# A change to a kernel

A Trainium2 kernel in raw Bass. Each change is traced through the code before it is run; then its result is given, and at the end why.

## The inputs

From the reference program:

~~~python
kernel_name = 'mk_gps_d1_gnn_r8_3eda02'
~~~

The reference program's inputs, by name, type and shape:

~~~text
x: float32 [6250, 256]
src: int32 [200000]
dst: int32 [200000]
L0_gnn_W: float32 [256, 256]
L0_gnn_att_src: float32 [8, 32]
L0_gnn_att_dst: float32 [8, 32]
L0_gnn_bias: float32 [256]
L0_mix_Wqkv: float32 [768, 256]
L0_mix_bqkv: float32 [768]
L0_mix_Wproj: float32 [256, 256]
L0_mix_bproj: float32 [256]
L0_mix_temperature: float32 [1, 8, 1, 1]
L0_ffn_gate_w: float32 [256, 16]
L0_ffn_gate_b: float32 [16]
L0_ffn_w1: float32 [16, 256, 512]
L0_ffn_b1: float32 [16, 512]
L0_ffn_w2: float32 [16, 512, 256]
L0_ffn_b2: float32 [16, 256]
L0_ffn_gamma: float32 [256]
L0_ffn_beta: float32 [256]
~~~

## The kernel

This version passes the check below. Parts that the changes do not touch are left out, as marked.

~~~python
from contextlib import ExitStack
import concourse.bass as bass
from concourse import mybir
F32 = mybir.dt.float32
BF16 = mybir.dt.bfloat16
I32 = mybir.dt.int32
U32 = mybir.dt.uint32
ALU = mybir.AluOpType
ACT = mybir.ActivationFunctionType
AXX = mybir.AxisListType.X
RMAX = bass.bass_isa.ReduceOp.max
P = 128
N = 6250
E = 200000
D = 256
H = 8
C = D // H
T = 50
NFULL = N // P
NREST = N - NFULL * P
BLOCKS = -(-N // P)
TILES_PER_CHUNK = 4
CHUNK = TILES_PER_CHUNK * P
CHUNKS = 392
STEPS = CHUNKS + BLOCKS - 1
ROW = D + H
V1 = C + 1
DIAGS = C // 2 + 1
HALF = H // 2
FEAT = (DIAGS - 1) * C
FCH = FEAT // P
WRAP = C + DIAGS - 1
NEXP, FF = 16, 512
SLOT_ROWS = 2 * P
SLOT_TILES = (2 * N - NEXP) // SLOT_ROWS + NEXP
EXP_TILES = -(-N // SLOT_ROWS) + 1
SPARE = NEXP * EXP_TILES
WR = 4
YR = 8
assert SLOT_TILES % WR == 0
LN_EPS = 1e-5
NORM_EPS = 1e-12
TINY = 1e-37
A_COEF, B_COEF, C_COEF = 0.5, 1.0, 1.0
SCALE = float(C) ** 0.25
SLOPE = 0.2
PAD_DST = 1 << 20
R = 4
OCT = 8
GT4 = 4
GW = GT4 * P
GROUPS_Q = -(-T // GT4)
SPAN = 2 * OCT
# ... lines 54 to 59 stand in the diff
assert CHUNKS * CHUNK >= E and CHUNKS == OCT * (T - 1)
def wait(eng, sem, value):
    if isinstance(value, int) and value <= 0:
        return
    eng.wait_ge(sem, value)
def pairs(eng, count, body):
    body(0, 0)
    body(1, 1)
    with eng.Fori(1, count // 2) as i:
        body(i * 2, 0)
        body(i * 2 + 1, 1)
def ring(eng, count, slots, body):
    for j in range(slots):
        body(j, j)
    with eng.Fori(1, count // slots) as i:
        for j in range(slots):
            body(i * slots + j, j)
def ring_peeled(eng, count, slots, body):
    ring(eng, count - slots, slots, body)
    for j in range(slots):
        body(count - slots + j, j)
def moments(dve, mv, st):
    m, v = mv[:, :, 0], mv[:, :, 1]
    dve.tensor_tensor(m, st[:, :, 1], st[:, :, 4], ALU.subtract)
    dve.tensor_tensor(st[:, :, 0], st[:, :, 2], st[:, :, 5], ALU.add)
    dve.drain()
    dve.tensor_tensor(v, m, m, ALU.mult)
    dve.drain()
    dve.tensor_scalar(v, v, 0.25, None, ALU.mult)
    dve.tensor_tensor(m, st[:, :, 1], st[:, :, 4], ALU.add)
    dve.drain()
    dve.scalar_tensor_tensor(out=v, in0=st[:, :, 0], scalar=1.0 / D, in1=v, op0=ALU.mult, op1=ALU.add)
    dve.tensor_scalar(m, m, 0.5, None, ALU.mult)
    dve.drain()
def bcast_rows(ap, n):
    return ap.unsqueeze(0).broadcast_to([P, n])
def gps_layer(nc, x, src, dst, gnn_W, att_src, att_dst, gnn_bias, Wqkv, bqkv, Wproj, bproj, temperature,
              gate_w, gate_b, w1, b1, w2, b2, gamma, beta, out):
    top = ExitStack()
    def sb(name, shape, dt=F32, ctx=None):
        return (ctx or top).enter_context(nc.sbuf_tensor(name, shape, dt))
    def ps(name, shape, ctx):
        return ctx.enter_context(nc.psum_tensor(name, shape, F32))
    def sem(name, ctx=None):
        return (ctx or top).enter_context(nc.semaphore(name))
    with top:
        node_rows = nc.dram_tensor("node_rows", (T * P, ROW), F32).ap()
        qn_dram = nc.dram_tensor("qn_dram", (TQ * P, D), F32).ap()
        src_pad = nc.dram_tensor("src_pad", (CHUNKS, CHUNK), I32).ap()
        dst_pad = nc.dram_tensor("dst_pad", (CHUNKS, CHUNK), I32).ap()
        slot_x = nc.dram_tensor("slot_x", ((SPARE + 1) * SLOT_ROWS, D), F32).ap()
        slot_y = nc.dram_tensor("slot_y", (SLOT_TILES * SLOT_ROWS, D), F32).ap()
        b1_cols = nc.dram_tensor("b1_cols", (NEXP, P, FF // P), F32).ap()
        resid = sb("resid", [P, T, D])
        ident = sb("ident", [P, P])
        iota_row = sb("iota_row", [P, P])
        iota_col = sb("iota_col", [P, 1])
        ones = sb("ones", [P, P])
        valid = sb("valid", [P, T])
        iota_bf = sb("iota_bf", [P, P], BF16)
        ident_bf = sb("ident_bf", [P, P], BF16)
        adm_parts = sb("adm_parts", [P, T, 3, 2 * H], BF16)
        b_gnn = sb("b_gnn", [P, D])
        acc = sb("acc", [P, T, ROW])
        early = ExitStack()
        wp_t = sb("wp_t", [P, 2, D], ctx=early)
        b_proj = sb("b_proj", [P, D], ctx=early)
        mix_w = sb("mix_w", [P, FCH, H, C], ctx=early)
        w_far = sb("w_far", [P, 2, P], ctx=early)
        w_lin = sb("w_lin", [P, 2, P], ctx=early)
        w_gram = sb("w_gram", [P, 2, P], ctx=early)
        k_col = sb("k_col", [P, 2], ctx=early)
        v_col = sb("v_col", [P, 2], ctx=early)
        c_col = sb("c_col", [P, 1], ctx=early)
        sel_sum = sb("sel_sum", [P, FEAT], ctx=early)
        sel_far = sb("sel_far", [P, P], ctx=early)
        head_ones = sb("head_ones", [P, P], ctx=early)
        W_Q = D + 2 * H
        HT = FEAT // 2
        GK = HT + 1
# ... lines 140 to 158 left out
        with ExitStack() as c:
# ... lines 160 to 206 left out
            def _(sp):
# ... lines 208 to 241 left out
            def _(pool):
                pool.memset(ident[:], 0.0)
# ... lines 244 to 248 left out
                pool.affine_select(out=ident[:], in_=ident[:], compare_op=ALU.not_equal, fill=1.0, base=0,
# ... lines 250 to 256 left out
            def _(dve):
# ... lines 258 to 270 left out
                dve.tensor_copy(ident_bf[:], ident[:])
                for half in range(2):
                    dve.tensor_reduce(once[:, half * C:(half + 1) * C], ident[:].rearrange("p (j i) -> p i j", i=C), AXX, ALU.add)
# ... lines 274 to 279 left out
                dve.tensor_tensor(sel_sum[:].rearrange("p (d i) -> p d i", i=C), once[:, 0:C].unsqueeze(1).broadcast_to([P, DIAGS - 1, C]),
                                  bass.AP(base.tensor, base.offset, [[base.ap[0][0], P], [1, DIAGS - 1], [1, C]]), ALU.add).then_inc(sel_built, 1)
                id4 = ident[:].rearrange("p (j a b) -> p j a b", j=HALF, a=2)
# ... lines 283 to 306 left out
            def _(pe):
                pe.wait_ge(ident_ready, 1)
                pe.wait_ge(sel_built, 1)
                for m in range(FCH):
                    mm = pe.transpose(p_meet[:, m * C:(m + 1) * C], sel_sum[0:C, m * P:(m + 1) * P], ident[0:C, 0:C])
                mm.then_inc(meet_turned, 1)
                pe.wait_ge(w_in, 5 * 16)
                for n, (a, _) in enumerate(turns):
                    if n >= 2:
                        pe.wait_ge(copied, n - 1)
                    pe.transpose(pt[n % 2][:, 0:P], a, ident[:]).then_inc(turned, 1)
                n = len(turns)
                pe.wait_ge(copied, n - 1)
                pe.transpose(pt[n % 2][:, 0:NEXP * FF // P], b1_raw[:], ident[0:NEXP * FF // P, 0:NEXP * FF // P]).then_inc(turned, 1)
# ... lines 321 to 328 left out
            def _(act):
                for n, (_, b) in enumerate(turns):
# ... lines 331 to 345 left out
        with ExitStack() as c:
            xn = [sb(f"xn{i}", [P, D], ctx=c) for i in range(2)]
            xt = [sb(f"xt{i}", [P, 2, P], ctx=c) for i in range(2)]
            row = [sb(f"row{i}", [P, ROW], ctx=c) for i in range(2)]
# ... lines 350 to 398 left out
            def _(act):
# ... lines 400 to 406 left out
                def body(t, s):
                    act.wait_ge(projected, t + 1)
                    wait(act, row_out[s], (t - s) * 8)
                    act.copy(row[s][:], p_row[:, 0:ROW])
                    act.copy(a_s[:, bass.ds(t, 1), :], p_row[:, D:D + H].unsqueeze(1))
                    act.copy(adm[:, bass.ds(t, 1), 0:H], p_row[:, ROW:ROW + H].unsqueeze(1)).then_inc(row_ready, 1)
# ... lines 413 to 436 left out
            def _(pe):
# ... lines 438 to 442 left out
                def turn(t, s):
                    pe.wait_ge(xn_ready, t + 1)
                    wait(pe, xt_ready, t)
                    pe.transpose(p_t[:, 0:P], xn[s][:, 0:P], ident[:])
                    pe.transpose(p_t[:, P:D], xn[s][:, P:D], ident[:]).then_inc(xt_in_psum, 1)
# ... lines 448 to 474 left out
                for g, bank in enumerate((p_row, p_qk)):
                    for m in range(FCH):
                        pe.transpose(bank[:, m * P:(m + 1) * P], main_sb[g][:, m * P:(m + 1) * P], ident[:])
                for m in range(FCH):
                    mm = pe.transpose(p_v[:, m * P:(m + 1) * P], tg_sb[m // 2][:, (m % 2) * P:(m % 2 + 1) * P], ident[:])
# ... lines 480 to 488 left out
            def _(dve):
# ... lines 490 to 555 left out
            def _(pool):
# ... lines 557 to 570 left out
            def _(sp):
# ... lines 572 to 580 left out
        with ExitStack() as c:
# ... lines 582 to 618 left out
            def _(sp):
                sp.dma_start(fd[:], dst_pad[:, 0:1].rearrange("c a -> a c"), allow_slow_non_contiguous=True).then_inc(first_in, 16)
            @block.gpsimd
            def _(pool):
# ... lines 623 to 629 left out
            def _(dve):
# ... lines 631 to 684 left out
            def _(pe):
# ... lines 686 to 688 left out
                for g in range(G4):
                    for bank, col in ((p_b, bcol), (p_slot, slotcol), (p_need, needcol)):
                        mm = pe.matmul(bank[0:1, g * P:(g + 1) * P], col[:, g:g + 1], ident[:], start=True, stop=True)
                mm.then_inc(b_turned, 1)
                for g in range(G4):
# ... lines 694 to 696 left out
                    for u in range(TILES_PER_CHUNK):
                        mm = pe.transpose(p_d[:, u * P:(u + 1) * P], d3[:, u, :], ident[:])
# ... lines 699 to 701 left out
        with ExitStack() as c:
            idx = [sb(f"idx{i}", [P, TC], I32, ctx=c) for i in range(R)]
            rows_g = sb("rows_g", [P, R, TC, ROW], ctx=c)
            msg = [sb(f"msg{i}", [P, TC, ROW], ctx=c) for i in range(2)]
# ... lines 706 to 716 left out
            p_m = [ps(f"p_m{i}", [P, 512], c) for i in range(2)]
            p_scr = [ps(f"p_scr{i}", [P, GW], c) for i in range(SCR)]
            p_y = ps("p_y", [P, GW], c)
# ... lines 720 to 779 left out
            def p_e(j):
                return p_m[j % 2][:, 512 - TC * 2 * H:512]
# ... lines 782 to 784 left out
            def _(pool):
                def last_use(ch):
                    return pool.value_load(first_row[0:1, bass.ds(ch - (R - 1), 1)], min_val=1, max_val=STEPS)
                def body(ch, j, done):
                    if done is not None:
# ... lines 790 to 802 left out
            def _(sp):
# ... lines 804 to 820 left out
            def _(act):
# ... lines 822 to 870 left out
                def body(s, k, n, last):
# ... lines 872 to 875 left out
                    act.activation(msg[j % 2][:, :, D:ROW], lg[j % 2][:], ACT.Exp).then_inc(weight_ready, 1)
                    widen(s + 1, j + 1)
                    if n is not None:
# ... lines 879 to 885 left out
            def _(dve):
# ... lines 887 to 894 left out
                def accumulate(s, j, b):
                    a = acc[:, bass.ds(b, 1), :].rearrange("p a f -> p (a f)")
                    dve.wait_ge(msg_summed, s + 1)
                    dve.tensor_tensor(a, a, p_m[j % 2][:, 0:ROW], ALU.add).then_inc(acc_added, 1)
# ... lines 899 to 911 left out
                def scale_y(n, g):
                    dve.wait_ge(y_summed, n * 2 + (g + 1))
                    dve.scalar_tensor_tensor(out=y_t[g][:], in0=p_y[:], scalar=v_col[:, g:g + 1], in1=r_norm[g][:],
                                             op0=ALU.add, op1=ALU.mult).then_inc(y_scaled, 1)
                def query(k, n, last):
                    if last is not None and k == 0:
# ... lines 918 to 920 left out
                    if n is None:
# ... lines 922 to 934 left out
                def body(s, k, n, last):
# ... lines 936 to 944 left out
                    dve.tensor_tensor(l[:], g3[:, :, D:ROW], pe3[:, :, 0:H], ALU.add)
# ... lines 946 to 954 left out
                    dve.tensor_tensor(m4, g3[:, :, 0:D].rearrange("p u (h e) -> p u h e", h=H), msg[j % 2][:, :, D:ROW].unsqueeze(3).broadcast_to([P, TC, H, C]), ALU.mult).then_inc(msg_ready, 1)
# ... lines 956 to 963 left out
            def _(pe):
# ... lines 965 to 980 left out
                def aggregate(s, j):
# ... lines 982 to 984 left out
                    for u in range(TC):
                        mm = pe.matmul(p_m[j % 2][:, 0:ROW], sel[j % 2][:, u * P:(u + 1) * P], msg[j % 2][:, u, :], start=(u == 0), stop=(u == TC - 1))
                    mm.then_inc(msg_summed, 1)
                def turn_queries(n, g):
# ... lines 989 to 991 left out
                    for t in range(GT4):
                        mm = pe.transpose(bank(f"T{g}")[:, t * P:(t + 1) * P], qs[:, t, g * P:(g + 1) * P], ident[:])
                    mm.then_inc(act_filled, 1)
                def sum_pairs(n, g, m):
                    pe.wait_ge(act_freed, act_count(n, f"T{g}"))
                    for h in range(HALF):
                        name = f"P{g}{m}{h}"
                        rows = slice(h * C, (h + 1) * C)
                        bank_free(pe, n, name)
                        pe.matmul(bank(name)[:], sel_sum[rows, m * P:(m + 1) * P], q_t[g][rows, :], start=True, stop=True).then_inc(act_filled, 1)
                def weigh(n, g, m):
                    if m == 0:
                        wait(pe, y_scaled, n * 2 + g)
                    for h in range(HALF):
                        name = f"P{g}{m}{h}"
                        pe.wait_ge(act_freed, act_count(n, name))
                        pe.matmul(p_y[h * C:(h + 1) * C, :], mix_w[:, m, g * HALF + h, :], feat[slot(name)][:], start=(m == 0), stop=False,
                                  skip_group_check=True).then_inc(feat_used, 1)
                def sum_far(n, g):
                    bank_free(pe, n, f"S{g}")
                    pe.matmul(bank(f"S{g}")[:], sel_far[:], q_t[g][:], start=True, stop=True).then_inc(act_filled, 1)
                def weigh_rest(n, g):
                    pe.wait_ge(act_freed, act_count(n, f"S{g}"))
                    pe.matmul(p_y[:], w_far[:, g, :], feat[slot(f"S{g}")][:], start=False, stop=False, skip_group_check=True).then_inc(feat_used, 1)
                    pe.matmul(p_y[:], w_lin[:, g, :], q_t[g][:], start=False, stop=True, skip_group_check=True).then_inc(y_summed, 1)
                def gram(n, g):
                    pe.wait_ge(act_freed, act_count(n, f"T{g}"))
                    bank_free(pe, n, f"G{g}")
                    pe.matmul(bank(f"G{g}")[:], w_gram[:, g, :], q_t[g][:], start=True, stop=True).then_inc(dve_filled, 1)
                def norm(n, g):
                    pe.wait_ge(dve_freed, dve_count(n, f"G{g}"))
                    bank_free(pe, n, f"N{g}")
                    pe.matmul(bank(f"N{g}")[:], head_ones[:], q_gram[g][:], start=True, stop=True).then_inc(act_filled, 1)
                def project(n, t2):
                    pe.wait_ge(y_scaled, n * 2 + 2)
                    bank_free(pe, n, f"O{t2}")
                    for a in range(2):
                        for m in range(2):
                            t = 2 * t2 + a
                            mm = pe.matmul(bank(f"O{t2}")[:, a * D:(a + 1) * D], y_t[m][:, t * P:(t + 1) * P], wp_t[:, m, :], start=(m == 0), stop=(m == 1))
                    mm.then_inc(dve_filled, 1)
                def query(n, k):
                    if k == 0:
                        turn_queries(n, 0)
                        turn_queries(n, 1)
                    elif k == 1:
                        sum_pairs(n, 0, 0)
                        gram(n, 0)
                    elif k == 2:
                        sum_pairs(n, 0, 1)
                        gram(n, 1)
                    elif k == 3:
                        weigh(n, 0, 0)
                        norm(n, 0)
                    elif k == 4:
                        weigh(n, 0, 1)
                        sum_pairs(n, 0, 2)
                        norm(n, 1)
                    elif k == 5:
                        sum_pairs(n, 0, 3)
                    elif k == 6:
                        weigh(n, 0, 2)
                        sum_far(n, 0)
                    elif k == 7:
                        weigh(n, 0, 3)
                        sum_pairs(n, 1, 0)
                    elif k == 8:
                        weigh_rest(n, 0)
                        sum_pairs(n, 1, 1)
                    elif k == 9:
                        weigh(n, 1, 0)
                    elif k == 10:
                        weigh(n, 1, 1)
                        sum_pairs(n, 1, 2)
                    elif k == 11:
                        sum_pairs(n, 1, 3)
                    elif k == 12:
                        weigh(n, 1, 2)
                        sum_far(n, 1)
                    elif k == 13:
                        weigh(n, 1, 3)
                        weigh_rest(n, 1)
# ... lines 1074 to 1079 stand in the diff
                    turn(s + 1, j + 1)
                    if not (isinstance(s, int) and s == 0):
                        aggregate(s - 1, (j - 1) % R)
# ... lines 1083 to 1088 stand in the diff
                aggregate(STEPS - 1, (STEPS - 1) % R)
        early.close()
        late = ExitStack()
        PHASES, TP = 5, T // 5
        xl = acc[:, :, 0:D]
        top_w = sb("top_w", [P, T, 2], ctx=late)
        places = sb("places", [P, 2, T], I32, ctx=late)
        y_places = sb("y_places", [P, 2, T], I32, ctx=late)
        exp_row = sb("exp_row", [1, P], I32, ctx=late)
        tile_row = sb("tile_row", [1, P], I32, ctx=late)
        g_b = sb("g_b", [P, D], ctx=late)
        be_b = sb("be_b", [P, D], ctx=late)
        with ExitStack() as c:
            gw = sb("gw", [P, 2, NEXP], ctx=c)
            gb = sb("gb", [P, NEXP], ctx=c)
            st = sb("m_st", [P, T, 6], ctx=c)
            ag = sb("m_ag", [P, T, 2], ctx=c)
            rs = sb("m_rs", [P, T], ctx=c)
            var_ready = sem("m_var_ready", c)
            std_ready = sem("m_std_ready", c)
            xt = [sb(f"m_xt{i}", [P, 2 * D], ctx=c) for i in range(2)]
            lgt = sb("m_lg", [P, T, NEXP], ctx=c)
            top8 = sb("top8", [P, T, 8], ctx=c)
            idx8 = sb("idx8", [P, T, 8], U32, ctx=c)
            idf = sb("idf", [P, T, 2], ctx=c)
            oh = [sb(f"oh{i}", [P, T, NEXP], ctx=c) for i in range(2)]
            oh_pos = [sb(f"oh_pos{i}", [P, TP, NEXP], ctx=c) for i in range(2)]
            moved = sb("moved", [P, NEXP], ctx=c)
            placey = sb("placey", [P, 2, T], ctx=c)
            cnt = sb("cnt", [P, TP, NEXP], ctx=c)
            tri = sb("tri", [P, P], ctx=c)
            pos = sb("pos", [P, TP, NEXP], ctx=c)
            toe = sb("toe", [P, NEXP, TP], ctx=c)
            keep = sb("keep", [P, NEXP, TP], ctx=c)
            run = sb("run", [P, NEXP, TP], ctx=c)
            offs = sb("offs", [P, NEXP], ctx=c)
            offs_i = sb("offs_i", [1, NEXP], I32, ctx=c)
            ti = sb("ti", [P, NEXP], I32, ctx=c)
            tf = sb("tf", [P, NEXP], ctx=c)
            zf = sb("zf", [P, NEXP], ctx=c)
            ends = sb("ends", [P, NEXP], ctx=c)
            base = sb("base", [P, NEXP], ctx=c)
            placef = sb("placef", [P, 2, T], ctx=c)
            ecmp = sb("ecmp", [P, NEXP], ctx=c)
            ecol = sb("ecol", [P, 2], ctx=c)
            used = sb("used", [P, 1], ctx=c)
            begin = sb("begin", [P, 1], ctx=c)
            zpad = sb("zpad", [P, SLOT_ROWS // P, D], ctx=c)
            p_x = [ps(f"m_px{i}", [P, 512], c) for i in range(2)]
            p_l = [ps(f"m_pl{i}", [P, 512], c) for i in range(2)]
            p_r = [ps(f"m_pr{i}", [P, 512], c) for i in range(2)]
            p_e = ps("m_pe", [P, 512], c)
            w_in = sem("m_w_in", c)
            scaled = sem("scaled", c)
            biased = sem("biased", c)
            xl_ready = sem("xl_ready", c)
            x_turned = sem("x_turned", c)
            xt_ready = sem("m_xt_ready", c)
            logits = sem("logits", c)
            logits_taken = sem("logits_taken", c)
            tops = sem("tops", c)
            exps = sem("exps", c)
            cnt_ready = sem("cnt_ready", c)
            ranked = sem("ranked", c)
            tri_ready = sem("tri_ready", c)
            places_ready = sem("places_ready", c)
            ends_ready = sem("ends_ready", c)
            padded = sem("padded", c)
            sent = sem("sent", c)
            ecol_ready = sem("ecol_ready", c)
            erow_in_psum = sem("erow_in_psum", c)
            block = c.enter_context(nc.Block())
            PC = TP * NEXP
            GT = 5
            GROUPS = TP // GT
            AHEAD = 3
            @block.sync
            def _(sp):
                sp.dma_start(gw[:], gate_w.rearrange("(c k) e -> k c e", k=P)).then_inc(w_in, 16)
                sp.dma_start(gb[:], bcast_rows(gate_b, NEXP)).then_inc(w_in, 16)
# ... lines 1169 to 1176 left out
            def _(dve):
                def scale(ph):
                    for g in range(ph * GROUPS, (ph + 1) * GROUPS):
                        a4 = acc[:, g * GT:(g + 1) * GT, 0:D].rearrange("p t (h e) -> p t h e", h=H)
                        dve.tensor_tensor(a4, a4, acc[:, g * GT:(g + 1) * GT, D:ROW].unsqueeze(3).broadcast_to([P, GT, H, C]), ALU.mult).then_inc(scaled, 1)
# ... lines 1182 to 1202 left out
                w = acc[:, :, D:ROW]
# ... lines 1204 to 1329 left out
            def _(act):
# ... lines 1331 to 1343 left out
            def _(pe):
                def turn(u, s):
                    pe.wait_ge(xl_ready, 2 * u + 2)
                    wait(pe, xt_ready, u - 1)
                    for a in range(2):
                        for k in range(2):
                            mm = pe.transpose(p_x[s][:, (2 * a + k) * P:(2 * a + k + 1) * P], xl[:, 2 * u + a, k * P:(k + 1) * P], ident[:])
# ... lines 1351 to 1380 left out
                for k in range(2):
                    mm = pe.matmul(p_e[0:1, k * P:(k + 1) * P], ecol[:, k:k + 1], ident[:], start=True, stop=True)
                mm.then_inc(erow_in_psum, 1)
            @block.gpsimd
            def _(pool):
# ... lines 1386 to 1404 left out
        with ExitStack() as c:
            KF = FF // P
            HALVES = SLOT_ROWS // P
# ... lines 1408 to 1417 left out
            p_y = [ps(f"e_py{i}", [P, HALVES * D], c) for i in range(2)]
# ... lines 1419 to 1431 left out
            def _(sp):
# ... lines 1433 to 1446 left out
            def _(pe):
                def turn(t, s):
                    pe.wait_ge(x_in[s], (t - s) * (16 // WR) + 16)
                    wait(pe, xt_ready, t)
                    for k in range(2):
                        for a in range(HALVES):
                            mm = pe.transpose(p_x[:, k * SLOT_ROWS + a * P:k * SLOT_ROWS + (a + 1) * P],
                                              xs[s][:, a, k * P:(k + 1) * P], ident[:])
# ... lines 1455 to 1464 left out
                def second(t, s):
                    pe.wait_ge(ht_ready, t + 1)
                    wait(pe, y_ready, t - 1)
                    for a in range(HALVES):
                        for k in range(KF):
                            mm = pe.matmul(p_y[s % 2][:, a * D:(a + 1) * D], ht[s % 2][:, k, a * P:(a + 1) * P], wb[s][:, k, :],
# ... lines 1471 to 1482 left out
            def _(act):
# ... lines 1484 to 1492 left out
            def _(dve):
# ... lines 1494 to 1497 left out
                def body(t, s):
# ... lines 1499 to 1503 left out
                    dve.tensor_tensor(ysb[s % 2][:], p_y[s % 2][:].rearrange("p (a f) -> p a f", a=HALVES),
# ... lines 1505 to 1509 left out
            def _(pool):
# ... lines 1511 to 1516 left out
        with ExitStack() as c:
# ... lines 1518 to 1532 left out
            def _(pool):
# ... lines 1534 to 1539 left out
            def _(act):
# ... lines 1541 to 1544 left out
            def _(dve):
# ... lines 1546 to 1583 left out
            def _(sp):
# ... lines 1585 to 1610 left out
~~~

## The check

Each version is built for the chip and then run in the instruction-level simulator with its race detector on. The run must end, and the outputs must be finite and agree with the reference within bounds. A version can fail by a data race, a semaphore race, a deadlock, NaN or inf, wrong values, a read of memory that it has not written, or a refusal by the build. The simulator fills memory that was never written with NaN and refuses most reads of bytes that still belong to an earlier tile. The race detector takes semaphore waits and drains, with what follows from them, as order. Queue order serves between TensorE's matmuls and transposes, except in the row-tile case below; on another engine it does not order a compute instruction's write after an earlier compute instruction's read, whatever the distance. It also counts as data races, when nothing orders them, two engines on one PSUM bank and 32-partition quadrant, reads included; two matmuls from different row tiles of one tiling mode into one bank and quadrant; and two Pool instructions in which different Q7 cores both read or both write the same 16 partitions, the cores being counted from each operand's start partition. A wait on an engine's compute instruction covers its earlier compute instructions. Most reads of SBUF or PSUM bytes last written under another tensor's name are refused, padding included.

## Change 1, to the kernel above

~~~diff
--- before.py
+++ after.py
@@ -54,6 +54,7 @@
 TQ = (GROUPS_Q + 1) * GT4
 SCR = 4
 FR = 8
+WARM, WARM_COLS = 4, 128
 PIECES = ("T0 T1 P000 P001 P002 P003 G0 P010 P011 P012 P013 G1 N0 P020 P021 P022 P023 N1 P030 P031 P032 P033 S0 P100 P101 P102 P103 "
           "P110 P111 P112 P113 P120 P121 P122 P123 P130 P131 P132 P133 S1 O0 O1").split()
 assert STEPS % OCT == 0 and GROUPS_Q * SPAN + OCT < STEPS and OCT % R == 0
@@ -1074,6 +1075,9 @@
                     elif k == 15:
                         project(n, 0)
                         project(n, 1)
+                def keep_warm(j):
+                    for _ in range(WARM):
+                        pe.matmul(p_m[j % 2][:, ROW:ROW + WARM_COLS], ident[:], sel_sum[:, 0:WARM_COLS], start=True, stop=True)
                 def body(s, k, n, last):
                     j = k % R
                     b = block_of(s + 1)
@@ -1083,6 +1087,8 @@
                     if n is not None:
                         query(n, k)
                     spread(s + 1, j + 1, b)
+                    if n is None or k == 14:
+                        keep_warm(j + 1)
                 turn(0, 0)
                 spread(0, 0, block_of(0))
                 rounds(pe, body)
~~~

### Trace

1. The hunks in order.
- Hunk 1 adds `WARM, WARM_COLS = 4, 128`.
- Hunk 2 adds `keep_warm(j)`: four matmuls into `p_m[j % 2][:, ROW:ROW + WARM_COLS]`, stationary `ident[:]`, moving `sel_sum[:, 0:WARM_COLS]`, each with `start=True, stop=True`, no wait and no increment.
- Hunk 3 calls `keep_warm(j + 1)` at the end of the TensorE `body`, after `spread(s + 1, j + 1, b)`, when `n is None or k == 14`.

2. Shapes and operands. `ROW = 264`, so the output is columns 264 to 391, all 128 partitions, in the one bank of `p_m[i]`, `[P, 512]` fp32. `sel_sum` is `[P, FEAT]` with `FEAT = 16 * 32 = 512`, so columns 0 to 127 are in range. Both inputs are fp32 in SBUF and the output is 128 columns of PSUM, which is legal for TensorE. No space is added.

3. Who writes the inputs? `ident` is written by `pool.memset` and `affine_select`. `sel_sum` is written whole by the `dve.tensor_tensor(sel_sum[:]...)` that increments `sel_built`. TensorE passed `pe.wait_ge(ident_ready, 1)` and `pe.wait_ge(sel_built, 1)` in the first block. `early.close()` comes after this block, so `sel_sum` is live.

4. Do the new columns overlap live bytes? `aggregate` writes `[:, 0:ROW]`, columns 0 to 263. `p_e(j)` is `p_m[j % 2][:, 512 - TC * 2 * H:512]`. The definition of `TC` is left out; with `TILES_PER_CHUNK = 4` the slice is 448 to 511. Columns 264 to 391 lie between the two, so the bytes are disjoint, but the bank is shared.

5. Written-bits. The Trainium skill, PSUM — Partial Sum Buffer, states that a first matmul clears the bits of the whole bank on the quadrants it writes and leaves the data, and that matmuls complete in program order. Is a group open in bank `(j + 1) % 2` when `keep_warm` runs? `aggregate(s - 1, (j - 1) % R)` runs `start=(u == 0)` to `stop=(u == TC - 1)` inside one call, earlier in the body, and the next one into that bank restarts with `start`. The lines of `spread` are left out; the call has returned before `keep_warm`. `p_y`, which stays open across steps, is another tensor. Cleared bits reach no printed open group.

6. Which engine reads this bank? VectorE does, in `accumulate`: `dve.wait_ge(msg_summed, s + 1)` and then `dve.tensor_tensor(a, a, p_m[j % 2][:, 0:ROW], ALU.add).then_inc(acc_added, 1)`. It also runs `dve.tensor_tensor(l[:], g3[:, :, D:ROW], pe3[:, :, 0:H], ALU.add)`. The binding of `pe3` is left out; `p_e` is the printed accessor for that part of `p_m`.

7. Banks by trip, `j = k % 4`, `STEPS = 392 + 49 - 1 = 440`.
- s = 0, j = 0: no `aggregate`; `spread(1, 1, b)`; a warm call would write `p_m[1]`.
- s = 1, j = 1: `aggregate(0, 0)` into `p_m[0]`, `msg_summed` to 1; `spread(2, 2, b)`; a warm call would write `p_m[0]`.
- k = 14, j = 2: `aggregate(s - 1, 1)` into `p_m[1]`; `spread(s + 1, 3, b)`; `keep_warm(3)` writes `p_m[1]`.
- s = 439, j = 3: `aggregate(438, 2)` into `p_m[0]`; `keep_warm(4)` writes `p_m[0]`.
`rounds` is left out, but `GROUPS_Q * SPAN + OCT = 13 * 16 + 8 = 216 < 440`, so many steps have no query group, and `query` skips from `k == 13` to `k == 15`. The warm matmuls always land in the bank of step s - 1 and step s + 1.

8. Are they ordered after `accumulate(s - 1)`? That read follows `msg_summed >= s`, raised in this same body. TensorE is ordered behind it by a wait on `acc_added` or on a later VectorE compute instruction. The waits at the head of `spread` are left out. Since `spread(s + 1)` precedes `keep_warm`, any such wait there would cover the warm matmuls too. This pair cannot be decided from the printed lines.

9. Are they ordered before VectorE's read for step s + 1? `keep_warm` is issued after `spread(s + 1, ...)` has returned, so every increment of `spread` sits on an earlier instruction. By the check's rule, a wait on an engine's compute instruction covers its earlier compute instructions, not later ones. The four matmuls carry no `then_inc`. The next printed TensorE increments are in body s + 1: `msg_summed` from `aggregate(s)`, which waits for messages of step s. VectorE's wait lines before the `l[:]` add are left out. The release that belongs to that read is the one from `spread(s + 1)`, which precedes the warm writes. Only a wait on a body s + 1 instruction would close the pair, and no printed line gives one: the place of `accumulate(s)` relative to the add is left out.

10. What does such a pair count as? The same skill page states that TensorE writing and VectorE reading one bank and quadrant collide even at disjoint columns, and that the guard must be by bank and quadrant. The check counts the same. The warm matmuls write all four quadrants.

11. Semaphores. No count changes, so no new wait can stall or be met early.

12. Weighing. Build, space, unwritten reads and semaphore counts close. Values are safe by steps 4 and 5. The open fault is the unsignalled write into `p_m[(j + 1) % 2]` just after VectorE is released onto that bank. It rests on a missing order, which the detector sees on any schedule, and it would be met at the first warm step. It would close only if VectorE is ordered after a TensorE instruction of body s + 1 before it reads the step s + 1 columns. The forecast is a PSUM bank data race between TensorE and VectorE.

Verdict before the run: it fails with a data race (chance of passing: 24 in 100).

### Result

The version failed with a data race.

~~~text
PsumBankConflict: PSUM bank conflict (core 0): DVE READ(p_m1) and the earlier PE WRITE(p_m1) both use PSUM bank 2, partitions 0-31, and nothing orders them: the earlier instruction is PE instruction #1478 and engine DVE is only synchronized with PE instructions through #1474.
Prior Instruction I-6728 :  PE Matmult out=[dt.float32@p_m1_set+264:[[512, 128], [1, 128]]] in=[dt.float32@sel_sum_set:[[512, 128], [1, 128]], dt.float32@ident_set:[[128, 128], [1, 128]]] start_tensor_calc=True stop_tensor_calc=True tile_size=(128, 128) tile_position=(0, 0) 
Current Instruction I-3688 : DVE TensorTensor out=[dt.float32@lg1_set:[[32, 128], [1, 32]]] in=[dt.float32@rows_g_set:R[DVE_tmp_3695][[4224, 128], [264, 4], [1, 8]], dt.float32@p_m1_set+448:[[512, 128], [16, 4], [1, 8]]] op=AluOpType.add 
~~~

## Trying a fix

Step 9 found this fault. DVE's `p_m1_set+448` read knows PE through #1474; PE #1478, a warm matmul at `p_m1_set+264`, is later. One repair puts these writes ahead of the release of that read: directly before `aggregate`'s group, its message wait precedes them, and `msg_summed` and then `spread`'s increment follow them.

~~~diff
--- before.py
+++ after.py
@@ -980,8 +980,10 @@
                                            adm_parts[:, bass.ds(b, 1), part, :].rearrange("p a f -> p (a f)"), start=(part == 0), stop=(part == 2))
                     mm.then_inc(dst_spread, 1)
-                def aggregate(s, j):
+                def aggregate(s, j, warm=False):
                     wait(pe, acc_added, s - 1)
                     pe.wait_ge(msg_ready, s + 1)
                     pe.wait_ge(sel_wide, s + 1)
+                    if warm:
+                        keep_warm(j)
                     for u in range(TC):
                         mm = pe.matmul(p_m[j % 2][:, 0:ROW], sel[j % 2][:, u * P:(u + 1) * P], msg[j % 2][:, u, :], start=(u == 0), stop=(u == TC - 1))
@@ -1084,10 +1086,8 @@
                     turn(s + 1, j + 1)
                     if not (isinstance(s, int) and s == 0):
-                        aggregate(s - 1, (j - 1) % R)
+                        aggregate(s - 1, (j - 1) % R, n is None or k == 14)
                     if n is not None:
                         query(n, k)
                     spread(s + 1, j + 1, b)
-                    if n is None or k == 14:
-                        keep_warm(j + 1)
                 turn(0, 0)
                 spread(0, 0, block_of(0))
~~~

The warm matmuls enter the same bank and quadrants as the group that follows at once, so the order that protects its first matmul should protect them, and VectorE's `msg_summed` wait covers them for `accumulate`, as `spread`'s increment does for the reported read. Columns 264 to 391 stay unused, and no count changes. Step 0 has no aggregate, and no warm call to lose. The remaining risk is that the left-out head of `aggregate` likely holds only the waits, but might place one elsewhere; this weighs little. Chance of passing: 93 in 100.

The patched version passed the check.

The run confirms that the warm matmuls are ordered when they directly precede `aggregate`'s group; the patched version was not run on a chip. The patch cures the fault and adds no wait. It gives up the place after `spread`, so the warm calls come behind `aggregate`'s waits on `acc_added`, `msg_ready` and `sel_wide`. The try called the head of `aggregate` left out, but its diff prints it: these three waits are all it holds, and all stand before the warm calls.

## Why change 1 failed

The rule comes from the Trainium skill, PSUM — Partial Sum Buffer: two engines on one bank and quadrant collide even at disjoint columns. Before the change, TensorE issued no write to that bank between `spread` and the read that it releases. A chip would be harmed when the two overlap: that page reports a collision error and wrong data for colliding reads (not run here).

The trace in hindsight. Steps 9 and 10 decided it, and they hold.

Steps 4, 6, 7 and 9 rested on left-out lines. The message settles three of them: offset 448 confirms `TC` as 4, `pe3` lies in `p_m`, and no later wait covers the warm writes. `rounds` in step 7 stays unseen, and so do the lines of `spread` on which step 8 rested. Step 12's "met at the first warm step" was a guess that the message does not confirm. Step 8's pair with `accumulate` is not the one reported. The patched version keeps the warm writes in `p_m`, beside the group that `accumulate` reads, and its run shows no conflict.

To carry over. When filler matmuls are added into spare columns of a PSUM tensor, list every other engine's access to that bank and quadrant, and check that each earlier access is ordered before the first filler matmul and that each later access, read or write, is ordered after the last one, as by a wait on a TensorE compute instruction at or after it.
